# A change to a kernel

A Trainium2 kernel in raw Bass. Each change is traced through the code before it is run; then its result is given, and at the end why.

## The inputs

From the reference program:

~~~python
kernel_name = 'mk_flamingo_gated_d1_seqx_r8_94e512'
~~~

The reference program's inputs, by name, type and shape:

~~~text
x: float32 [16, 128, 128]
ctx_768: float32 [16, 120, 96]
g_xattn: float32 [1]
g_ffn: float32 [1]
L0_xattn_ln1_g: float32 [128]
L0_xattn_ln1_b: float32 [128]
L0_xattn_ln2_g: float32 [96]
L0_xattn_ln2_b: float32 [96]
L0_xattn_Wq: float32 [128, 128]
L0_xattn_bq: float32 [128]
L0_xattn_Wk: float32 [96, 128]
L0_xattn_bk: float32 [128]
L0_xattn_Wv: float32 [96, 128]
L0_xattn_bv: float32 [128]
L0_xattn_Wo: float32 [128, 128]
L0_xattn_bo: float32 [128]
L0_ffn_wqkv: float32 [2, 128, 1536]
L0_ffn_q_scale: float32 [2, 64]
L0_ffn_k_scale: float32 [2, 64]
L0_ffn_wo: float32 [2, 512, 128]
L0_ffn_ln_g: float32 [2, 128]
L0_ffn_ln_b: float32 [2, 128]
L0_ffn_w1: float32 [2, 128, 682]
L0_ffn_b1: float32 [2, 682]
L0_ffn_w2: float32 [2, 341, 128]
L0_ffn_b2: float32 [2, 128]
~~~

## The kernel

This version passes the check below. Parts that the changes do not touch are left out, as marked.

~~~python
from contextlib import ExitStack
import numpy as np
import concourse.bass as bass
from concourse import mybir
F32 = mybir.dt.float32
F32R = mybir.dt.float32r
ALU = mybir.AluOpType
ACT = mybir.ActivationFunctionType
AX = mybir.AxisListType
B, N, D = 16, 128, 128
NC, DC = 120, 96
HEADS, DH, W = 8, 64, 64
INNER = HEADS * DH
PAIRS = HEADS // 2
DEPTH = 2
HID = int(D * 4 * 2 / 3)
CH = [(0, 128), (128, 128), (256, HID - 256)]
GB = 4
NG = B // GB
XB = 2
NX = B // XB
ALL = DEPTH * B
KC = DC + 1
EPS = 1e-5
FAR = 1e30
LN_SCALE = 2.0 ** 16
LN_BACK = 8.0 * float(np.log(2.0))
# ... lines 28 to 46 left out
def build(nc, x, ctx_768, g_xattn, g_ffn, ln1_g, ln1_b, ln2_g, ln2_b, Wq, bq, Wk, bk, Wv, bv, Wo, bo,
          wqkv, q_scale, k_scale, wo, ln_g, ln_b, w1, b1, w2, b2, rot, mask, ident, out):
    ctx = ExitStack()
    with ctx:
        def sb(name, shape, dt=F32):
            return ctx.enter_context(nc.sbuf_tensor(name, shape, dt))
        def sem(name):
            return ctx.enter_context(nc.semaphore(name))
        def sem2(name):
            return [sem(name + "0"), sem(name + "1")]
        def sb2(name, shape, dt=F32):
            return [sb(name + "0", shape, dt), sb(name + "1", shape, dt)]
# ... lines 59 to 118 left out
        ps = ctx.enter_context(nc.psum_tensor("ps", [128, 8, 512], F32))
        QB, KB, VB, TQ, TK, SA, SB, OB = range(8)
        Y, DEV, VAR = slice(0, N), slice(N, 2 * N), slice(2 * N, 3 * N)
# ... lines 122 to 130 left out
        x_st, x_rs, x_z, x_zc, x_zT, x_cT, x_1T, x_c1T = (
            sem(n) for n in ("x_st", "x_rs", "x_z", "x_zc", "x_zT", "x_cT", "x_1T", "x_c1T"))
        x_t_ps, x_t, x_v_ps, x_v, x_s, x_nm, x_p, x_ri = (
            sem(n) for n in ("x_t_ps", "x_t", "x_v_ps", "x_v", "x_s", "x_nm", "x_p", "x_ri"))
        x_pT_ps, x_pT, x_y_ps, x_res, x_st2, x_rs2, x_z2, x_T2, x_out = (
            sem(n) for n in ("x_pT_ps", "x_pT", "x_y_ps", "x_res", "x_st2", "x_rs2", "x_z2", "x_T2", "x_out"))
# ... lines 137 to 140 left out
        tq_done, tk_done, aq_done, ak_done, mk_done = (sem(n) for n in ("tq_done", "tk_done", "aq_done", "ak_done", "mk_done"))
        qT_ps, kT_ps, qT_ready, kT_ready, v_ready = (sem(n) for n in ("qT_ps", "kT_ps", "qT_ready", "kT_ready", "v_ready"))
        s_ps = sem("s_ps")
        nm_done, p_done, ri_ready, pn_ready, pt_ps, pt_ready = (
            sem2(n) for n in ("nm_done", "p_done", "ri_ready", "pn_ready", "pt_ps", "pt_ready"))
        o_ps, oT_ready, y_ps, x_upd = (sem(n) for n in ("o_ps", "oT_ready", "y_ps", "x_upd"))
        m_ps, d2_ready, var_ps, lnl_done, rstd_ready, hn_ready = (
            sem(n) for n in ("m_ps", "d2_ready", "var_ps", "lnl_done", "rstd_ready", "hn_ready"))
        ha_ps, hg_ps, gl_ready, u_ready = (
            [sem(f"{n}{c}") for c in range(3)] for n in ("ha_ps", "hg_ps", "gl_ready", "u_ready"))
        f_acc, f_upd, fh_hi, fh_lo, f_T, f_out, stored = (
            sem(n) for n in ("f_acc", "f_upd", "fh_hi", "fh_lo", "f_T", "f_out", "stored"))
        class Batch:
            def __init__(self, i):
                self.i = i
                self.j = i % 2
                self.layer = i // B
                self.b = i % B
        class Step:
            def __init__(self, n):
                self.n = n
            def at(self, d):
                return Batch(self.n + d)
            def on(self, d):
                return 0 <= self.n + d < ALL
            def pair(self, d):
                i = self.n + d
                return i // XB if 0 <= i < B and i % XB == XB - 1 else None
            def group(self, d):
                i = self.n + d
                return i // GB if 0 <= i < ALL and i % GB == GB - 1 else None
        FIRST, LAST = -16, ALL + 4
        def pipeline(step, before={}):
            for n in range(FIRST, LAST + 1):
                before.get(n, lambda: None)()
                step(Step(n))
        def passed(eng, s, value):
            if value > 0:
                eng.wait_ge(s, value)
        def apart(s, value, k):
            nc.vector.wait_ge(s, value)
            nc.vector.memset(mark_v[:, k:k + 1], 0.0)
        def h_of(b):
            return xs[:, bass.ds(b, 1), 0:N].rearrange("p o n -> p (o n)")
        def halves(t, b, nb):
            return t[0:64, bass.ds(b, nb), 0:N], t[64:128, bass.ds(b, nb), 1:N + 1]
        def wcols(layer, part):
            return slice((layer * 3 + part) * INNER, (layer * 3 + part + 1) * INNER)
        XCH = ((0, 2), (2, 4), (4, 8), (8, 16))
        CCH = ((0, 2), (2, 8), (8, 16))
        @block.sync
        def _(sp):
            def rows(t, src, ch):
                return t[:, ch[0]:ch[1], :], src[ch[0]:ch[1]].rearrange("b n d -> n b d")
# ... lines 195 to 222 left out
        def _(pool):
# ... lines 224 to 228 left out
            T = nc.gpsimd.tensor_tensor
            def tables_(l):
                pool.wait_ge(ld_small, 16 * 4)
                T(ctab[:, l, :, :], rott[:, 0:2, :], qks[:, l, :, :], ALU.mult).then_inc(tab_done, 1)
                for u in range(2):
                    T(stab[:, l, :, u * 32:u * 32 + 32], rott[:, 2:4, u * 32:u * 32 + 32],
                      qks[:, l, :, (1 - u) * 32:(1 - u) * 32 + 32], ALU.mult).then_inc(tab_done, 1)
            def weights_low(layer, k):
                part = (1, 0, 2)[k]
                pool.wait_ge(whi_done, layer * 3 + k + 1)
                T(wqkv_lo[:, wcols(layer, part)], raw_flat[:, wcols(layer, part)], wqkv_hi[:, wcols(layer, part)].bitcast(F32),
                  ALU.subtract).then_inc(wlo_done, 1)
            def context_normed(p):
                pool.wait_ge(x_rs, 3 * p + 3)
                for i in range(XB):
                    b = p * XB + i
                    nc.gpsimd.tensor_scalar(ct[:, b, :], ct[:, b, :], mv[0:NC, p, XB + i, 0:1], r1[0:NC, p, XB + i:XB + i + 1],
                                            ALU.subtract, ALU.mult).then_inc(x_zc, 1)
            def token_low(p):
                pool.wait_ge(xh_hi, p + 1)
                at = slice(p * XB, p * XB + XB)
                T(h_lo[:, at, :], xs[:, at, 0:N], h_hi[:, at, :].bitcast(F32), ALU.subtract).then_inc(xh_lo, 1)
            def group_low(g):
                pool.wait_ge(fh_hi, g + 1)
                at = slice(g * GB, g * GB + GB)
                T(h_lo[:, at, :], xs[:, at, 0:N], h_hi[:, at, :].bitcast(F32), ALU.subtract).then_inc(fh_lo, 1)
            def normalise(m, a):
                pool.wait_ge(ri_ready[a], m.i + 1)
                T(pp[m.j][:, a, :, :], pp[m.j][:, a, :, :],
                  pri[m.j][:, a * 4:a * 4 + 4].unsqueeze(2).to_broadcast([128, PAIRS, 128]), ALU.mult).then_inc(pn_ready[a], 1)
            def rotate(m, s):
                part = slice(s * INNER, (s + 1) * INNER)
                pool.wait_ge((tq_done, tk_done)[s], m.i + 1)
                T(cs[m.j][:, part], cs[m.j][:, part], sn[m.j][:, part], ALU.add).then_inc((aq_done, ak_done)[s], 1)
            def unit_k(m):
                k = cs[m.j][:, INNER:2 * INNER].rearrange("p (h d) -> p h d", d=DH)
                pool.wait_ge(ak_done, m.i + 1)
                pool.wait_ge(r_ready, m.i + 1)
                T(k, k, rr[m.j][:, HEADS:2 * HEADS].unsqueeze(2).to_broadcast([128, HEADS, DH]), ALU.mult).then_inc(mk_done, 1)
            def clamped(m):
                pool.wait_ge(redq_done, m.i + 1)
                pool.wait_ge(redk_done, m.i + 1)
                nc.gpsimd.tensor_scalar(ssc[m.j][:], ss[m.j][:], 1e-24, None, ALU.max).then_inc(ss_ready, 1)
            def step(s):
                if s.pair(13) is not None:
                    context_normed(s.pair(13))
                if s.on(3):
                    rotate(s.at(3), 1)
                if s.on(1):
                    normalise(s.at(1), 1)
                if s.on(3):
                    clamped(s.at(3))
                if s.on(1):
                    normalise(s.at(1), 0)
                if s.group(-5) is not None and s.group(-5) < NG:
                    group_low(s.group(-5))
                if s.pair(6) is not None:
                    token_low(s.pair(6))
                if s.on(3):
                    unit_k(s.at(3))
                    rotate(s.at(3), 0)
            tables_(0)
            pipeline(step, before={-9: lambda: weights_low(0, 0), -7: lambda: weights_low(0, 1), -5: lambda: weights_low(0, 2),
                                   -3: lambda: tables_(1), 2: lambda: weights_low(1, 0), 3: lambda: weights_low(1, 1),
                                   4: lambda: weights_low(1, 2)})
        @block.tensor
        def _(pe):
            mm, tr = nc.tensor.matmul, nc.tensor.transpose
            def pairs_by(i):
                return min(max((i + 1) // XB, 0), NX)
            def groups_by(i):
                return min(max((i + 1) // GB, 0), 2 * NG)
            def weights_turned():
                pe.wait_ge(ld_id, 16)
                pe.wait_ge(ld_xw, 16 * 4)
                tr(ps[:, OB, 0:D], wq_s[:], idn[:])
                tr(ps[:, OB, D:D + DC], wk_s[:], idn[0:DC, 0:DC])
                tr(ps[:, OB, D + KC:D + KC + DC], wv_s[:], idn[0:DC, 0:DC]).then_inc(wT_ps, 1)
            def weights_folded():
                pe.wait_ge(wT_done, 2)
                pe.wait_ge(ld_cols, 16 * 7)
                pe.wait_ge(ld_b, 16)
                wk_, wv_ = wT[:, D:D + KC], wT[:, D + KC:D + 2 * KC]
                mm(ps[:, TQ, 0:KC], wT[:, 0:D], wk_, start=True, stop=True)
                mm(ps[0:KC, TQ, KC:KC + 1], wk_, cols[:, 4:5], start=True, stop=True)
                mm(ps[0:KC, TQ, D:2 * D], wv_, wo_s[:], start=True, stop=False)
                mm(ps[0:KC, TQ, D:2 * D], hot[:], bo_s[:], start=False, stop=True).then_inc(fold_ps, 1)
            def bias_fold():
                pe.wait_ge(ld_ffn, 16 * 7)
                for l in range(DEPTH):
                    for s in range(2):
                        for c, (o, m) in enumerate(CH):
                            k = l * 6 + s * 3 + c
                            last = mm(ps[0:m, OB, k:k + 1], w1_raw[:, l, s * HID + o:s * HID + o + m], lgb[:, 1, l:l + 1],
                                      start=True, stop=True)
                last.then_inc(b1_ps, 1)
            def qkv(m, part):
                whi, wlo = wqkv_hi[:, wcols(m.layer, part)], wqkv_lo[:, wcols(m.layer, part)]
                hi, lo = h_hi[:, m.b, :], h_lo[:, m.b, :]
                mm(ps[:, part, :], hi, whi, start=True, stop=False)
                mm(ps[:, part, :], hi, wlo, start=False, stop=False)
                mm(ps[:, part, :], lo, whi, start=False, stop=True).then_inc((q_ps, k_ps, v_ps)[part], 1)
            def project_k(m):
                if m.b == 0:
                    pe.wait_ge(wlo_done, 3 * m.layer + 1)
                if m.layer == 0 and m.b % XB == 0:
                    pe.wait_ge(xh_lo, m.b // XB + 1)
                if m.layer == 1 and m.b % GB == 0:
                    pe.wait_ge(fh_lo, m.b // GB + 1)
                passed(pe, tk_done, m.i)
                if m.i <= B:
                    passed(pe, x_res, XB * pairs_by(m.i + 3))
                qkv(m, 1)
            def project_q(m):
                if m.b == 0:
                    pe.wait_ge(wlo_done, 3 * m.layer + 2)
                passed(pe, tq_done, m.i)
                if m.i <= B:
                    passed(pe, x_1T, pairs_by(m.i + 5))
                passed(pe, f_upd, 2 * groups_by(m.i - 6))
                qkv(m, 0)
            def project_v(m):
                if m.b == 0:
                    pe.wait_ge(wlo_done, 3 * m.layer + 3)
                passed(pe, v_ready, m.i)
                if m.i <= B:
                    passed(pe, x_t, pairs_by(m.i + 7))
                passed(pe, u_ready[2], groups_by(m.i - 3))
                qkv(m, 2)
            def tokens_T(p):
                n = p * XB + XB - 1 - 9
                pe.wait_ge(x_z, XB * p + XB)
                passed(pe, tq_done, n + 4)
                passed(pe, x_1T, p)
                passed(pe, f_upd, 2 * groups_by(n - 2))
                for i in range(XB):
                    last = tr(ps[:, QB, i * 128:i * 128 + 128], zx[:, p * XB + i, :], idn[:])
                last.then_inc(x_zT, 1)
            def context_T(p):
                n = p * XB + XB - 1 - 8
                pe.wait_ge(x_zc, XB * p + XB)
                passed(pe, nm_done[1], n + 2)
                passed(pe, x_pT, p)
                for i in range(XB):
                    last = tr(ps[0:DC, SB, i * NC:(i + 1) * NC], ct[:, p * XB + i, :], idn[0:NC, 0:NC])
                last.then_inc(x_cT, 1)
            def query_in(p):
                n = p * XB + XB - 1 - 8
                if p == 0:
                    pe.wait_ge(fold_done, 3)
                pe.wait_ge(x_1T, p + 1)
                passed(pe, v_ready, n + 1)
                passed(pe, x_t, p)
                passed(pe, gl_ready[1], groups_by(n - 2))
                mm(ps[0:KC, VB, 0:XB * N], mq[:], x1T[:], start=True, stop=True).then_inc(x_t_ps, 1)
            def context_scores(p):
                n = p * XB + XB - 1 - 8
                pe.wait_ge(x_t, p + 1)
                pe.wait_ge(x_c1T, p + 1)
                passed(pe, u_ready[1], groups_by(n - 2))
                for i in range(XB):
                    last = mm(ps[:, SB, i * NC:(i + 1) * NC], xtT[:, i, :], c1T[:, i, :], start=True, stop=True)
                last.then_inc(x_s, 1)
            def values_in(p):
                n = p * XB + XB - 1 - 8
                passed(pe, kT_ready, n + 3)
                passed(pe, x_out, 2 * p)
                passed(pe, u_ready[0], groups_by(n - 2))
                for i in range(XB):
                    last = mm(ps[0:NC, TK, i * D:(i + 1) * D], c1T[:, i, :], wvo[:], start=True, stop=True)
                last.then_inc(x_v_ps, 1)
            def probs_T(p):
                pe.wait_ge(x_p, XB * p + XB)
                for i in range(XB):
                    last = tr(ps[0:NC, SB, i * N:(i + 1) * N], xp[:, i, :], idn[:])
                last.then_inc(x_pT_ps, 1)
            def mix(p):
                n = p * XB + XB - 1 - 8
                pe.wait_ge(x_pT, p + 1)
                pe.wait_ge(x_v, p + 1)
                passed(pe, tk_done, n + 5)
                for i in range(XB):
                    last = mm(ps[:, KB, i * D:(i + 1) * D], xpT[:, i, :], xv[:, i, :], start=True, stop=True)
                last.then_inc(x_y_ps, 1)
            def out_T(p):
                n = p * XB + XB - 1 - 8
                pe.wait_ge(x_z2, XB * p + XB)
                passed(pe, pt_ready[1], n + 2)
                passed(pe, x_v, p + 1)
                for i in range(XB):
                    last = tr(ps[:, TK, i * N:(i + 1) * N], zo[:, i, :], idn[:])
                last.then_inc(x_T2, 1)
            def rows_q(m):
                pe.wait_ge(aq_done, m.i + 1)
                passed(pe, pt_ready[0], m.i - 1)
                passed(pe, gl_ready[0], groups_by(m.i - 4))
                for c in range(PAIRS):
                    last = tr(ps[:, TQ, c * 128:(c + 1) * 128], cs[m.j][:, c * 128:(c + 1) * 128], idn[:])
                last.then_inc(qT_ps, 1)
            def rows_k(m):
                pe.wait_ge(mk_done, m.i + 1)
                passed(pe, pt_ready[1], m.i - 1)
                if m.i < B:
                    passed(pe, x_out, 2 * pairs_by(m.i + 5))
                passed(pe, u_ready[0], groups_by(m.i - 4))
                for c in range(PAIRS):
                    last = tr(ps[:, TK, c * 128:(c + 1) * 128], cs[m.j][:, INNER + c * 128:INNER + (c + 1) * 128], idn[:])
                last.then_inc(kT_ps, 1)
            def scores_(m):
                pe.wait_ge(qT_ready, m.i + 1)
                pe.wait_ge(kT_ready, m.i + 1)
                passed(pe, nm_done[0], m.i)
                passed(pe, nm_done[1], m.i)
                if m.i < B:
                    passed(pe, x_pT, pairs_by(m.i + 6))
                passed(pe, u_ready[1], groups_by(m.i - 4))
                passed(pe, f_out, groups_by(m.i - 7) - NG)
                for c in range(PAIRS):
                    for a in range(2):
                        r = slice(a * 64, a * 64 + 64)
                        last = mm(ps[:, SA + a, c * 128:(c + 1) * 128], qT[m.j][r, c, :], kT[m.j][r, c, :], start=True, stop=True)
                last.then_inc(s_ps, 1)
            def weights_T(m, a):
                pe.wait_ge(pn_ready[a], m.i + 1)
                passed(pe, (qT_ready, kT_ready)[a], min(m.i + 2, ALL))
                if a == 1 and m.i < B:
                    passed(pe, x_v, pairs_by(m.i + 7))
                for c in range(PAIRS):
                    last = tr(ps[:, TQ + a, c * 128:(c + 1) * 128], pp[m.j][:, a, c, :], idn[:])
                last.then_inc(pt_ps[a], 1)
            def attend(m):
                passed(pe, hn_ready, m.i)
                if m.i == 0:
                    pe.wait_ge(b1_done, 3)
                pe.wait_ge(v_ready, m.i + 1)
                pe.wait_ge(pt_ready[0], m.i + 1)
                pe.wait_ge(pt_ready[1], m.i + 1)
                for c in range(PAIRS):
                    for a in range(2):
                        h = 2 * c + a
                        last = mm(ps[a * 64:a * 64 + 64, OB, c * 128:(c + 1) * 128], vv[m.j][:, h * DH:(h + 1) * DH],
                                  pT[m.j][:, a, c, :], start=True, stop=True)
                last.then_inc(o_ps, 1)
            def out_proj(m):
                if m.i == 0:
                    pe.wait_ge(ld_out, 16 * 4)
                pe.wait_ge(oT_ready, m.i + 1)
                for c in range(PAIRS):
                    last = mm(ps[:, OB, Y], wo_raw[:, m.layer, c, :], oT[m.j][:, c, :], start=(c == 0), stop=(c == PAIRS - 1))
                last.then_inc(y_ps, 1)
            def deviation(m):
                if m.i == 0:
                    pe.wait_ge(cen_ok, 1)
                pe.wait_ge(x_upd, 2 * m.i + 2)
                mm(ps[:, OB, DEV], cen[:], h_of(m.b), start=True, stop=True).then_inc(m_ps, 1)
            def variance(m):
                pe.wait_ge(d2_ready, m.i + 1)
                mm(ps[:, OB, VAR], ones[:], dsq[:], start=True, stop=True).then_inc(var_ps, 1)
            def hidden(g, c, s, bank):
                o, m = CH[c]
                layer, b = g // NG, (g % NG) * GB
                hg = hn[:, b:b + GB, :].rearrange("p b n -> p (b n)")
                mm(ps[0:m, bank, :], w1g[:, layer, s * HID + o:s * HID + o + m], hg, start=True, stop=True).then_inc(
                    (ha_ps, hg_ps)[s][c], 1)
            def gate_in_1(g):
                n = g * GB + GB - 1 + 2
                if g % NG == 0:
                    pe.wait_ge(layer_w1, g // NG + 1)
                pe.wait_ge(hn_ready, GB * g + GB)
                pe.wait_ge(v_ready, min(n + 1, ALL))
                hidden(g, 1, 1, VB)
            def value_in_0(g):
                n = g * GB + GB - 1 + 2
                pe.wait_ge(pt_ready[1], min(n + 1, ALL))
                passed(pe, x_out, 2 * pairs_by(n + 7))
                hidden(g, 0, 0, TK)
            def gate_in_0(g):
                n = g * GB + GB - 1 + 2
                pe.wait_ge(pt_ready[0], min(n + 1, ALL))
                hidden(g, 0, 1, TQ)
            def value_in_1(g):
                n = g * GB + GB - 1 + 2
                pe.wait_ge(nm_done[1], min(n + 2, ALL))
                passed(pe, x_c1T, pairs_by(n + 8))
                passed(pe, f_out, groups_by(n - 6) - NG)
                hidden(g, 1, 0, SB)
            def gate_in_2(g):
                n = g * GB + GB - 1 + 2
                pe.wait_ge(tq_done, min(n + 4, ALL))
                passed(pe, x_1T, pairs_by(n + 8))
                hidden(g, 2, 1, QB)
            def value_in_2(g):
                n = g * GB + GB - 1 + 2
                pe.wait_ge(gl_ready[1], g + 1)
                passed(pe, x_t, pairs_by(n + 8))
                hidden(g, 2, 0, VB)
            def back(g, c):
                o, m = CH[c]
                pe.wait_ge(u_ready[c], g + 1)
                if c == 0:
                    pe.wait_ge(gl_ready[2], g + 1)
                mm(ps[:, QB, :], w2_raw[0:m, g // NG, c, :], uu[0:m, c, :], start=(c == 0), stop=(c == 2)).then_inc(f_acc, 1)
            def final_T(g):
                n = g * GB + GB - 1 + 5
                pe.wait_ge(f_upd, 2 * g + 2)
                pe.wait_ge(nm_done[1], min(n + 2, ALL))
                passed(pe, u_ready[1], groups_by(n - 2))
                passed(pe, f_out, g - NG)
                for i in range(GB):
                    last = tr(ps[:, SB, i * 128:(i + 1) * 128], stg[:, i, :], idn[:])
                last.then_inc(f_T, 1)
            def step(s):
                p8, g2, g5 = s.pair(8), s.group(-2), s.group(-5)
                if p8 is not None:
                    context_T(p8)
                if g2 is not None:
                    gate_in_1(g2)
                    value_in_0(g2)
                    gate_in_0(g2)
                if p8 is not None:
                    query_in(p8)
                if g2 is not None:
                    value_in_1(g2)
                    gate_in_2(g2)
                    value_in_2(g2)
                if s.on(2):
                    rows_k(s.at(2))
                if g5 is not None and g5 >= NG:
                    final_T(g5)
                if g2 is not None:
                    back(g2, 0)
                if s.on(2):
                    rows_q(s.at(2))
                if p8 is not None:
                    context_scores(p8)
                if s.on(0):
                    out_proj(s.at(0))
                if g2 is not None:
                    back(g2, 1)
                if p8 is not None:
                    values_in(p8)
                if s.pair(9) is not None:
                    tokens_T(s.pair(9))
                if g2 is not None:
                    back(g2, 2)
                if s.on(1):
                    project_v(s.at(1))
                if p8 is not None:
                    probs_T(p8)
                if s.on(0):
                    deviation(s.at(0))
                if s.on(1):
                    weights_T(s.at(1), 1)
                if p8 is not None:
                    mix(p8)
                if s.on(0):
                    variance(s.at(0))
                if s.on(2):
                    scores_(s.at(2))
                if s.on(1):
                    weights_T(s.at(1), 0)
                if s.on(4):
                    project_q(s.at(4))
                if p8 is not None:
                    out_T(p8)
                if s.on(5):
                    project_k(s.at(5))
                if s.on(1):
                    attend(s.at(1))
            weights_turned()
            weights_folded()
            pipeline(step, before={-5: bias_fold})
        @block.scalar
        def _(act):
            A = nc.scalar.activation
            act.dma_start(wk_s[:], Wk).then_inc(ld_xw, 16)
            act.dma_start(wv_s[:], Wv).then_inc(ld_xw, 16)
            for k, v in enumerate((ln1_g, ln1_b, ln2_g, ln2_b, bq)):
                n = v.shape[0]
                act.dma_start(cols[0:n, k:k + 1], v.rearrange("(p o) -> p o", o=1)).then_inc(ld_cols, 16)
            act.dma_start(wT[:, D + DC:D + KC], bk.rearrange("(p o) -> p o", o=1)).then_inc(ld_cols, 16)
            act.dma_start(wT[:, D + KC + DC:D + 2 * KC], bv.rearrange("(p o) -> p o", o=1)).then_inc(ld_cols, 16)
            act.dma_start(bo_s[:], bo.rearrange("(o d) -> o d", o=1)).then_inc(ld_b, 16)
            act.dma_start(gates[:, 0:1], g_xattn.rearrange("(o d) -> o d", o=1).partition_broadcast(128)).then_inc(ld_gate, 16)
            act.dma_start(gates[:, 1:2], g_ffn.rearrange("(o d) -> o d", o=1).partition_broadcast(128)).then_inc(ld_gate, 16)
            act.wait_ge(ld_gate, 16 * 2)
            A(tg[:], gates[:], ACT.Tanh).then_inc(tanh_done, 1)
            nc.scalar.preload_act_table_set("natural_log_exp_and_others")
            act.wait_ge(cst_v, 9)
            def weights_high(layer, k):
                part = (1, 0, 2)[k]
                act.wait_ge(ld_w[layer], 16)
                A(wqkv_hi[:, wcols(layer, part)], raw_flat[:, wcols(layer, part)], ACT.Copy).then_inc(whi_done, 1)
            def norms(p):
                act.wait_ge(x_st, 8 * p + 8)
                A(lnv[:, p, 0:XB], mv[:, p, 0:XB, 1], ACT.Ln, bias=eps2t[:], scale=1.0 + EPS).then_inc(x_rs, 1)
                A(lnv[0:NC, p, XB:2 * XB], mv[0:NC, p, XB:2 * XB, 1], ACT.Ln, bias=epst[0:NC, :]).then_inc(x_rs, 1)
                act.wait_ge(x_rs, 3 * p + 2)
                A(r1[:, p, :], lnv[:, p, :], ACT.Exp, scale=-0.5).then_inc(x_rs, 1)
            def tokens_affine(p):
                act.wait_ge(x_zT, p + 1)
                A(x1T[:], ps[:, QB, 0:XB * N], ACT.Identity, scale=cols[:, 0:1], bias=cols[:, 1:2]).then_inc(x_1T, 1)
            def context_affine(p):
                act.wait_ge(x_cT, p + 1)
                A(c1T[0:DC, :, :].rearrange("p b n -> p (b n)"), ps[0:DC, SB, 0:XB * NC], ACT.Identity, scale=cols[0:DC, 2:3],
                  bias=cols[0:DC, 3:4]).then_inc(x_c1T, 1)
            def query_out(p):
                act.wait_ge(x_t_ps, p + 1)
                A(xtT[:].rearrange("p b n -> p (b n)"), ps[0:KC, VB, 0:XB * N], ACT.Identity, bias=mb[:]).then_inc(x_t, 1)
            def context_exps(p):
                act.wait_ge(x_nm, 2 * p + 2)
                for i in range(XB):
                    A(xp[:, i, :], ps[:, SB, i * NC:(i + 1) * NC], ACT.Exp, bias=nmb[:, i:i + 1], scale=float(D) ** -0.5,
                      accum_out=xsum[:, i:i + 1]).then_inc(x_p, 1)
            def values_out(p):
                act.wait_ge(x_v_ps, p + 1)
                A(xv[:].rearrange("p b n -> p (b n)"), ps[0:NC, TK, 0:XB * D], ACT.Copy).then_inc(x_v, 1)
            def probs_out(p):
                act.wait_ge(x_pT_ps, p + 1)
                A(xpT[:].rearrange("p b n -> p (b n)"), ps[0:NC, SB, 0:XB * N], ACT.Copy).then_inc(x_pT, 1)
            def norm_out(p):
                act.wait_ge(x_st2, 2 * XB * p + 2 * XB)
                A(lnv2[:], mv2[:, :, 1], ACT.Ln, bias=epst[:]).then_inc(x_rs2, 1)
                act.wait_ge(x_rs2, 2 * p + 1)
                A(r2[:], lnv2[:], ACT.Exp, scale=-0.5).then_inc(x_rs2, 1)
            def results(p):
                act.wait_ge(x_T2, p + 1)
                lo, hi = halves(xs, p * XB, XB)
                A(lo, ps[0:64, TK, 0:XB * N].rearrange("p (b n) -> p b n", b=XB), ACT.Copy).then_inc(x_out, 1)
                A(hi, ps[64:128, TK, 0:XB * N].rearrange("p (b n) -> p b n", b=XB), ACT.Copy).then_inc(x_out, 1)
            def squares(m, s):
                act.wait_ge((q_ps, k_ps)[s], m.i + 1)
                A(sqr[m.j][:, s * INNER:(s + 1) * INNER], ps[:, s, :], ACT.Square).then_inc((sqq_done, sqk_done)[s], 1)
            def lengths(m):
                act.wait_ge(ss_ready, m.i + 1)
                A(lns[m.j][:], ssc[m.j][:], ACT.Ln, scale=LN_SCALE).then_inc(ln_done, 1)
                act.wait_ge(ln_done, m.i + 1)
                A(rr[m.j][:], lns[m.j][:], ACT.Exp, scale=-0.5, bias=backt[:]).then_inc(r_ready, 1)
            def weights(m, a):
                act.wait_ge(nm_done[a], m.i + 1)
                for c in range(PAIRS):
                    A(pp[m.j][:, a, c, :], pp[m.j][:, a, c, :], ACT.Exp, bias=nm[m.j][:, a * 4 + c:a * 4 + c + 1],
                      scale=-1.0, accum_out=psum_[m.j][:, a * 4 + c:a * 4 + c + 1]).then_inc(p_done[a], 1)
            def weights_out(m, a):
                act.wait_ge(pt_ps[a], m.i + 1)
                A(pT[m.j][:, a, :, :].rearrange("p c n -> p (c n)"), ps[:, TQ + a, :], ACT.Copy).then_inc(pt_ready[a], 1)
            def heads_out(m):
                act.wait_ge(o_ps, m.i + 1)
                A(oT[m.j][:].rearrange("p c n -> p (c n)"), ps[:, OB, :], ACT.Copy).then_inc(oT_ready, 1)
            def q_rows(m):
                act.wait_ge(qT_ps, m.i + 1)
                A(qT[m.j][:].rearrange("p c n -> p (c n)"), ps[:, TQ, :], ACT.Copy).then_inc(qT_ready, 1)
            def dev_square(m):
                act.wait_ge(m_ps, m.i + 1)
                A(dsq[:], ps[:, OB, DEV], ACT.Square).then_inc(d2_ready, 1)
            def dev_rstd(m):
                act.wait_ge(var_ps, m.i + 1)
                A(lnl[:], ps[:, OB, VAR], ACT.Ln, bias=epst[:]).then_inc(lnl_done, 1)
                act.wait_ge(lnl_done, m.i + 1)
                A(rstd[:], lnl[:], ACT.Exp, scale=-0.5).then_inc(rstd_ready, 1)
            def gelu(g, c, bank):
                o, m = CH[c]
                act.wait_ge(hg_ps[c], g + 1)
                A(gl[0:m, c, :], ps[0:m, bank, :], ACT.Gelu, bias=b1_all[0:m, g // NG, 3 + c:4 + c]).then_inc(gl_ready[c], 1)
            def step(s):
                p8, g2 = s.pair(8), s.group(-2)
                if s.on(1):
                    weights(s.at(1), 1)
                if g2 is not None:
                    nc.scalar.preload_act_table_set("gelu_and_others")
                    gelu(g2, 1, VB)
                if p8 is not None:
                    context_affine(p8)
                if s.on(0):
                    heads_out(s.at(0))
                if g2 is not None:
                    gelu(g2, 0, TQ)
                if p8 is not None:
                    query_out(p8)
                if g2 is not None:
                    gelu(g2, 2, QB)
                    nc.scalar.preload_act_table_set("natural_log_exp_and_others")
                if s.on(1):
                    weights(s.at(1), 0)
                if s.on(4):
# ... lines 714 to 740 left out
            def first_high():
                for k in range(3):
                    weights_high(0, k)
# ... lines 744 to 746 left out
        def _(dve):
            V = nc.vector
# ... lines 749 to 757 left out
            def row(t, b):
                return t[:, bass.ds(b, 1), :].rearrange("p o d -> p (o d)")
# ... lines 760 to 774 left out
            def normed(p):
                dve.wait_ge(x_rs, 3 * p + 3)
                for i in range(XB):
                    V.tensor_scalar(zx[:, p * XB + i, :], row(xt, p * XB + i), mv[:, p, i, 0:1], r1[:, p, i:i + 1],
                                    ALU.subtract, ALU.mult).then_inc(x_z, 1)
            def turned():
                dve.wait_ge(wT_ps, 1)
                V.tensor_copy(wT[:, 0:D + DC], ps[:, OB, 0:D + DC]).then_inc(wT_done, 1)
                V.tensor_copy(wT[:, D + KC:D + KC + DC], ps[:, OB, D + KC:D + KC + DC]).then_inc(wT_done, 1)
            def folded():
                dve.wait_ge(tanh_done, 1)
                dve.wait_ge(fold_ps, 1)
                V.tensor_copy(mq[:], ps[:, TQ, 0:KC]).then_inc(fold_done, 1)
                V.tensor_copy(mb[:], ps[0:KC, TQ, KC:KC + 1]).then_inc(fold_done, 1)
                V.tensor_scalar(wvo[:], ps[0:KC, TQ, D:2 * D], tg[0:KC, 0:1], None, ALU.mult).then_inc(fold_done, 1)
            def centring():
                V.tensor_tensor(cen[:], idn[:], ones[:], ALU.subtract).then_inc(cen_ok, 1)
            def maxima(p):
                dve.wait_ge(x_s, p + 1)
                V.tensor_reduce(nmx[:], ps[:, SB, 0:XB * NC].rearrange("p (b n) -> p b n", b=XB), AX.X, ALU.max).then_inc(x_nm, 1)
                dve.wait_ge(x_nm, 2 * p + 1)
                V.tensor_scalar(nmb[:], nmx[:], -float(D) ** -0.5, None, ALU.mult).then_inc(x_nm, 1)
            def context_sums(p):
                dve.wait_ge(x_p, XB * p + XB)
                V.reciprocal(xri[:], xsum[:]).then_inc(x_ri, 1)
            def residual(p):
                dve.wait_ge(x_ri, p + 1)
                dve.wait_ge(x_y_ps, p + 1)
                for i in range(XB):
                    V.scalar_tensor_tensor(out=row(xt, p * XB + i), in0=ps[:, KB, i * D:(i + 1) * D], scalar=xri[:, i:i + 1],
                                           in1=row(xt, p * XB + i), op0=ALU.mult, op1=ALU.add).then_inc(x_res, 1)
                apart(x_res, XB * p + XB, 3)
                for i in range(XB):
                    V.bn_stats(bst2[:, i, :], row(xt, p * XB + i)).then_inc(x_st2, 1)
                apart(x_st2, 2 * XB * p + XB, 4)
                for i in range(XB):
                    V.bn_aggr(mv2[:, i, :], bst2[:, i, :]).then_inc(x_st2, 1)
            def stack_in(p):
                dve.wait_ge(x_rs2, 2 * p + 2)
                for i in range(XB):
                    V.tensor_scalar(zo[:, i, :], row(xt, p * XB + i), mv2[:, i, 0:1], r2[:, i:i + 1],
                                    ALU.subtract, ALU.mult).then_inc(x_z2, 1)
            def token_high(p):
                dve.wait_ge(x_out, 2 * p + 2)
                at = slice(p * XB, p * XB + XB)
                V.tensor_copy(h_hi[:, at, :], xs[:, at, 0:N]).then_inc(xh_hi, 1)
            def group_high(g):
                dve.wait_ge(f_upd, 2 * g + 2)
                at = slice(g * GB, g * GB + GB)
                V.tensor_copy(h_hi[:, at, :], xs[:, at, 0:N]).then_inc(fh_hi, 1)
            def bias_sum():
                dve.wait_ge(ld_b1, 16 * 12)
                dve.wait_ge(b1_ps, 1)
                for c, (o, m) in enumerate(CH):
                    V.tensor_tensor(b1_all[0:m, :, c::3], ps[0:m, OB, 0:12].rearrange("p (l s c) -> p l s c", l=2, s=2)[:, :, :, c],
                                    b1_raw[0:m, :, c::3], ALU.add).then_inc(b1_done, 1)
            def w1_in():
                dve.wait_ge(ld_ffn, 16 * 7)
                for l in range(DEPTH):
                    V.tensor_scalar(w1g[:, l, :], w1_raw[:, l, :], lgb[:, 0, l:l + 1], None, ALU.mult).then_inc(layer_w1, 1)
            def heads(t, s):
                return t[:, s * INNER:(s + 1) * INNER].rearrange("p (h d) -> p h d", d=DH)
            def turns(m, s):
                if m.b == 0:
                    dve.wait_ge(tab_done, 3 * m.layer + 3)
                dve.wait_ge((sqq_done, sqk_done)[s], m.i + 1)
                if s == 1:
                    passed(dve, kT_ps, m.i - 1)
                x_, done = ps[:, QB + s, :].rearrange("p (h d) -> p h d", d=DH), (tq_done, tk_done)[s]
                V.tensor_tensor(heads(cs[m.j], s), x_, ctab[:, m.layer, s, :].unsqueeze(1).to_broadcast([128, HEADS, DH]), ALU.mult)
                for u in range(2):
                    o_, i_ = slice(u * 32, u * 32 + 32), slice(32 - u * 32, 64 - u * 32)
                    last = V.tensor_tensor(heads(sn[m.j], s)[:, :, o_], x_[:, :, i_],
                                           stab[:, m.layer, s, o_].unsqueeze(1).to_broadcast([128, HEADS, 32]), ALU.mult)
                last.then_inc(done, 1)
            def squared(m, s):
                dve.wait_ge((sqq_done, sqk_done)[s], m.i + 1)
                V.tensor_reduce(ss[m.j][:, s * HEADS:(s + 1) * HEADS], heads(sqr[m.j], s), AX.X, ALU.add).then_inc(
                    (redq_done, redk_done)[s], 1)
            def maxima_(m, a):
                if m.i == 0:
                    dve.wait_ge(ld_small, 16 * 4)
                dve.wait_ge(r_ready, m.i + 1)
                apart(s_ps, m.i + 1, a)
                for c in range(PAIRS):
                    h = 2 * c + a
                    last = V.tensor_tensor_reduce(out=pp[m.j][:, a, c, :], in0=ps[:, SA + a, c * 128:(c + 1) * 128], in1=msk[:],
                                                  scale=rr[m.j][:, h:h + 1], scalar=3e38, op0=ALU.add, op1=ALU.min,
                                                  accum_out=nm[m.j][:, a * 4 + c:a * 4 + c + 1])
                last.then_inc(nm_done[a], 1)
            def inverse(m, a):
                dve.wait_ge(p_done[a], PAIRS * m.i + PAIRS)
                V.reciprocal(pri[m.j][:, a * 4:a * 4 + 4], psum_[m.j][:, a * 4:a * 4 + 4]).then_inc(ri_ready[a], 1)
            def k_rows(m):
                dve.wait_ge(kT_ps, m.i + 1)
                V.tensor_copy(kT[m.j][:].rearrange("p c n -> p (c n)"), ps[:, TK, :]).then_inc(kT_ready, 1)
            def v_rows(m):
                dve.wait_ge(v_ps, m.i + 1)
                V.tensor_copy(vv[m.j][:], ps[:, VB, :]).then_inc(v_ready, 1)
            def attn_residual(m):
                dve.wait_ge(y_ps, m.i + 1)
                for t, q in zip(halves(xs, m.b, 1), (0, 64)):
                    t = t.rearrange("p o n -> p (o n)")
                    V.tensor_tensor(t, ps[q:q + 64, OB, Y], t, ALU.add).then_inc(x_upd, 1)
            def normed_h(m):
                dve.wait_ge(rstd_ready, m.i + 1)
                V.tensor_tensor(hn[:, m.b, :], ps[:, OB, DEV], rstd[:], ALU.mult).then_inc(hn_ready, 1)
            def gate(g, c, bank):
                o, m = CH[c]
                dve.wait_ge(gl_ready[c], g + 1)
                dve.wait_ge(ha_ps[c], g + 1)
                V.scalar_tensor_tensor(out=uu[0:m, c, :], in0=ps[0:m, bank, :], scalar=b1_all[0:m, g // NG, c:c + 1],
                                       in1=gl[0:m, c, :], op0=ALU.add, op1=ALU.mult).then_inc(u_ready[c], 1)
            def update(g):
                layer, b = g // NG, (g % NG) * GB
                dve.wait_ge(f_acc, 3 * g + 3)
                for t, q in zip(halves(xs, b, GB), (0, 64)):
                    V.scalar_tensor_tensor(out=t if layer == 0 else stg[q:q + 64, :, :],
                                           in0=ps[q:q + 64, QB, :].rearrange("p (b n) -> p b n", b=GB),
                                           scalar=lgb[q:q + 64, 2, layer:layer + 1], in1=t, op0=ALU.add, op1=ALU.add).then_inc(f_upd, 1)
            def result(g):
                dve.wait_ge(f_T, g - NG + 1)
                b = (g - NG) * GB
                V.scalar_tensor_tensor(out=xt[:, b:b + GB, :], in0=ps[:, SB, :].rearrange("p (b n) -> p b n", b=GB),
                                       scalar=tg[:, 1:2], in1=xt[:, b:b + GB, :], op0=ALU.mult, op1=ALU.add).then_inc(f_out, 1)
            def step(s):
                p8, g2, g5, g6 = s.pair(8), s.group(-2), s.group(-5), s.group(-6)
                if s.on(1):
                    maxima_(s.at(1), 1)
                    maxima_(s.at(1), 0)
                if s.on(3):
                    turns(s.at(3), 0)
                if g6 is not None and g6 < NG:
                    group_high(g6)
                if g2 is not None:
                    gate(g2, 0, TK)
                if s.on(1):
                    inverse(s.at(1), 1)
                if g2 is not None:
                    gate(g2, 1, SB)
                if s.on(3):
                    squared(s.at(3), 0)
                if s.on(2):
                    k_rows(s.at(2))
                if g2 is not None:
                    gate(g2, 2, VB)
                if p8 is not None:
                    maxima(p8)
                if s.pair(6) is not None:
                    token_high(s.pair(6))
                if s.on(0):
                    attn_residual(s.at(0))
                if s.pair(17) is not None:
                    stats(s.pair(17))
                if s.pair(14) is not None:
                    normed(s.pair(14))
                if s.on(1):
                    inverse(s.at(1), 0)
                if g5 is not None and g5 >= NG:
                    result(g5)
                if s.on(4):
                    turns(s.at(4), 1)
                    squared(s.at(4), 1)
                if p8 is not None:
                    context_sums(p8)
                if g2 is not None:
                    update(g2)
                if p8 is not None:
                    residual(p8)
                if s.on(1):
                    v_rows(s.at(1))
                if s.on(0):
                    normed_h(s.at(0))
                if p8 is not None:
                    stack_in(p8)
            def early():
                dve.wait_ge(ld_id, 16)
                dve.wait_ge(cst_v, 9)
                centring()
                turned()
            pipeline(step, before={-12: early, -9: folded, -4: bias_sum, -2: w1_in})
_INS = ["x", "ctx_768", "g_xattn", "g_ffn"] + ["L0_xattn_" + n for n in (
    "ln1_g", "ln1_b", "ln2_g", "ln2_b", "Wq", "bq", "Wk", "bk", "Wv", "bv", "Wo", "bo")] + ["L0_ffn_" + n for n in (
    "wqkv", "q_scale", "k_scale", "wo", "ln_g", "ln_b", "w1", "b1", "w2", "b2")]
def kernel(**inputs):
    import concourse.bacc as _bacc
    from concourse.bass_utils import run_bass_kernel_spmd as _run
    nc = _bacc.Bacc("TRN2", target_bir_lowering=False, num_devices=1)
    given = {n: np.ascontiguousarray(inputs[n]) for n in _INS}
    given |= dict(zip(("rot_table", "window_masks", "identity"), tables()))
    arrays, args = {}, []
    for name, a in given.items():
        arrays[f"in_{name}_dram"] = a
        args.append(nc.dram_tensor(f"in_{name}_dram", a.shape, mybir.dt.from_np(a.dtype), kind="ExternalInput").ap())
    args.append(nc.dram_tensor("out_0_dram", (B, N, D), F32, kind="ExternalOutput").ap())
    build(nc, *args)
    r = _run(nc, [arrays], core_ids=[0])
    return r.results[0]["out_0_dram"]
~~~

## The check

Each version is built for the chip and then run in the instruction-level simulator with its race detector on. The run must end, and the outputs must be finite and agree with the reference within bounds. A version can fail by a data race, a semaphore race, a deadlock, NaN or inf, wrong values, a read of memory that it has not written, or a refusal by the build. The simulator fills memory that was never written with NaN and refuses most reads of bytes that still belong to an earlier tile.

## Change 1, to the kernel above

~~~diff
--- before.py
+++ after.py
@@ -352,8 +352,8 @@
                     pe.wait_ge(wlo_done, 3 * m.layer + 3)
                 passed(pe, v_ready, m.i)
                 if m.i <= B:
-                    passed(pe, x_t, pairs_by(m.i + 7))
-                passed(pe, u_ready[2], groups_by(m.i - 3))
+                    passed(pe, x_t, pairs_by(m.i + 6))
+                passed(pe, u_ready[2], groups_by(m.i - 4))
                 qkv(m, 2)
             def tokens_T(p):
                 n = p * XB + XB - 1 - 9
@@ -377,7 +377,7 @@
                 if p == 0:
                     pe.wait_ge(fold_done, 3)
                 pe.wait_ge(x_1T, p + 1)
-                passed(pe, v_ready, n + 1)
+                passed(pe, v_ready, n + 2)
                 passed(pe, x_t, p)
                 passed(pe, gl_ready[1], groups_by(n - 2))
                 mm(ps[0:KC, VB, 0:XB * N], mq[:], x1T[:], start=True, stop=True).then_inc(x_t_ps, 1)
@@ -495,7 +495,7 @@
                 if g % NG == 0:
                     pe.wait_ge(layer_w1, g // NG + 1)
                 pe.wait_ge(hn_ready, GB * g + GB)
-                pe.wait_ge(v_ready, min(n + 1, ALL))
+                pe.wait_ge(v_ready, min(n + 2, ALL))
                 hidden(g, 1, 1, VB)
             def value_in_0(g):
                 n = g * GB + GB - 1 + 2
@@ -571,8 +571,6 @@
                     tokens_T(s.pair(9))
                 if g2 is not None:
                     back(g2, 2)
-                if s.on(1):
-                    project_v(s.at(1))
                 if p8 is not None:
                     probs_T(p8)
                 if s.on(0):
@@ -587,10 +585,12 @@
                     scores_(s.at(2))
                 if s.on(1):
                     weights_T(s.at(1), 0)
+                if p8 is not None:
+                    out_T(p8)
+                if s.on(2):
+                    project_v(s.at(2))
                 if s.on(4):
                     project_q(s.at(4))
-                if p8 is not None:
-                    out_T(p8)
                 if s.on(5):
                     project_k(s.at(5))
                 if s.on(1):
@@ -941,12 +941,11 @@
                     update(g2)
                 if p8 is not None:
                     residual(p8)
-                if s.on(1):
-                    v_rows(s.at(1))
+                    stack_in(p8)
+                if s.on(2):
+                    v_rows(s.at(2))
                 if s.on(0):
                     normed_h(s.at(0))
-                if p8 is not None:
-                    stack_in(p8)
             def early():
                 dve.wait_ge(ld_id, 16)
                 dve.wait_ge(cst_v, 9)
~~~

### Trace

1. The diff, hunk by hunk.
 - `project_v`: two thresholds change, `x_t` to `pairs_by(m.i + 6)` and `u_ready[2]` to `groups_by(m.i - 4)`. It writes bank VB.
 - `query_in`: `v_ready` goes from `n + 1` to `n + 2`. It writes VB.
 - `gate_in_1`: `v_ready` goes from `min(n + 1, ALL)` to `min(n + 2, ALL)`. It writes VB.
 - PE `step`: `project_v(s.at(1))` leaves its place after `back(g2, 2)`.
 - PE `step`: after `weights_T(s.at(1), 0)` come `out_T(p8)` (bank TK), `project_v(s.at(2))`, then `project_q`.
 - DVE `step`: `stack_in(p8)` moves ahead of `v_rows`, which becomes `v_rows(s.at(2))`. Buffers are `zo` and `vv`.

2. `project_v` on VB: does each threshold name every earlier tenant? Batch m now runs in step n = m-2.
 - Its `query_in` predecessor in that step has n+8 = m+6, and `pairs_by(i)` is `(i+1)//2`.
 - First trip, m=0, n=-2: pairs ran at n=-7, -5 and -3, so three are needed; `pairs_by(6)` = 3.
 - m=1, n=-1: pair 3 is issued earlier in the same step; `pairs_by(7)` = 4.
 - m=9, n=7: pair 7 is the last; `pairs_by(15)` = 8. Later m clamp at 8, and the guard `m.i <= B` drops a wait that PE has already met.
 - Group tenants use n-2 = m-4. For g=0, n=5, m=7: `groups_by(3)` = 1, so `gate(0, 2, VB)` has read VB first. For m=6, `groups_by(2)` = 0, and no group has run.
 - g=6 is at n=29, m=31: `groups_by(27)` = 7, which includes g=6.
 - The previous projection is covered by `passed(pe, v_ready, m.i)`, since `v_rows(m-1)` brings the count to m.

3. `query_in` and `gate_in_1`: are they protected from the V projection that now runs one batch further ahead?
 - Before step n the last projection is m=n+1, from step n-1, and its `v_rows` makes `v_ready` equal n+2.
 - `query_in` at n=-1 waits for 1, covering m=0 from step -2. At n=-3 the value -1 is skipped, and VB has no projection yet. At n=7 it waits for 9, which is m=8.
 - `gate_in_1` for g=0 (n=5) waits for 7, which is m=6. For g=7 (n=33) it waits for `min(35, 32)` = 32, the final count.
 - `value_in_2` follows `gate_in_1` on PE with `gl_ready[1]` and `x_t` waits. No new V projection falls between them, because `project_v` is later in the step.
 - The changed thresholds match the shift, so no bank overlap on VB follows.

4. `vv` has two buffers, and V is now produced two steps ahead. Can `v_rows(n+2)` overwrite `vv[n%2]` while `attend(n)` reads it?
 - `attend(n)` is issued at the end of step n-1 with `.then_inc(o_ps, 1)`; `heads_out(n)` waits for that, and `out_proj(n)` in step n has `pe.wait_ge(oT_ready, m.i + 1)`.
 - That wait precedes `project_v(n+2)` on PE, and `v_rows` waits `v_ps, m.i + 1`. The reads are therefore finished by a semaphore chain, not by issue order alone.
 - `attend(n+1)` in step n reads the other buffer, and its `v_ready` threshold n+2 was met by step n-1.
 - With n=0: `v_rows(2)` writes `vv[0]`, `attend(0)` ran in step -1, and `attend(1)` reads `vv[1]`.

5. Operands of the earlier projection: are they written yet?
 - `project_k(m)` runs in step m-5 and has waited for `xh_lo` or `fh_lo`; `project_v(m)` is three steps later on the same engine.
 - For weights, m=0 waits `wlo_done` 3, from `weights_low(0, 2)` before Pool step -5. m=16 in step 14 waits 6, from before Pool step 4.
 - Layer 1's `group_high(0)` is in step 9 and rewrites batches 0 to 3; their last V reader is m=3 in step 1. Moving V earlier only widens that gap.

6. `out_T` now precedes `project_q`. Is TK free, and is the data there?
 - `pe.wait_ge(x_z2, XB * p + XB)` covers `zo`, and `x_v` covers the context values. `pt_ready[1]` at n+2 covers the transposed weights of batch n+1, issued earlier in the step.
 - `rows_k(n+2)` left TK earlier, and `weights_T(n+1, 1)` waited for its `kT_ready`.
 - `project_q` writes QB, a different bank, so `results` may read TK beside it.

7. Does the new PE order wait in a circle with the new DVE order? Take an odd n with `p8` set.
 - PE: `mix`, `variance`, `scores_(n+2)`, `weights_T(n+1,0)`, `out_T`, `project_v(n+2)`, `project_q(n+4)`, `project_k(n+5)`, `attend(n+1)`.
 - DVE: `residual`, `stack_in`, `v_rows(n+2)`, `normed_h(n)`. `out_T` needs `stack_in`, and `v_rows` needs the later `project_v`. With `stack_in` still behind `v_rows` this would have been a cycle; the last hunk puts it in front.
 - `residual` needs `x_y_ps` from `mix`, before `out_T`. `turns(n+4, 1)`, earlier on DVE, needs K from step n-1. `update` needs `back`, also earlier.
 - `normed_h(n)` is now held by a later projection. Its next waiter is `attend(n+1)` through `passed(pe, hn_ready, m.i)`, after `project_v`. Nothing between `variance` and `project_v` waits for `hn_ready`.
 - `weights_T(n+1,0)` needs `pn_ready[0]`: `inverse(n+1,0)` on DVE stands before `residual`, and `normalise` on Pool follows it. This branch holds no cycle.

8. ACT: `stack_in` needs `x_rs2` from `norm_out(p8)`, and `out_T` now blocks `project_q(n+4)`. Could ACT wait for `q_ps` of n+4 before `norm_out`?
 - That order would be a circle: `norm_out`, `stack_in`, `out_T`, `project_q`, `squares(n+4, 0)`, `norm_out`.
 - The ACT step after `if s.on(4):` is left out, so the place of `norm_out` relative to the Q squares is not visible.
 - `turns(s.at(4), 1)` in mid-step on DVE needs K squares of batch n+4, so that `on(4)` line may well be the K squares. `project_k(n+4)` is in step n-1 and closes that reading. The Q squares of n+4 are first needed by `turns(s.at(3), 0)` in step n+1, so they may stand at the end. No printed line shows the circle.

9. `stack_in` directly behind `residual`: is there a stale read?
 - `dve.wait_ge(x_rs2, 2 * p + 2)` follows `norm_out`, which waits `x_st2` at `2 * XB * p + 2 * XB`, so `mv2` and `r2` are complete. The `xt` rows precede through `apart(x_res, ...)`.
 - `zo` from pair p-1 was read by `out_T` two steps back on PE; `x_y_ps` of this pair, awaited in `residual`, comes from a later PE matmul, and matmuls complete in program order, as the Trainium skill states in "TensorE: Matmul & The Clock Gate".

10. Ends of the pipeline: `project_v(s.at(2))` and `v_rows(s.at(2))` both use `on(2)`, giving steps -2 to 29 and 32 pairs. The counts match, and nothing is left waiting.

11. Weighing: the riskiest new access is the write of VB one step earlier, closed by `pairs_by(m.i + 6)`, `groups_by(m.i - 4)` and the raised `v_ready` thresholds. The rewrite of `vv` is closed by `oT_ready` ahead of `v_ps`. The remaining risk is a hang through the unseen ACT order. On the printed lines the version is expected to pass.

Verdict before the run: it passes the check (chance of passing: 79 in 100).

### Result

The version passed the check.

## Why change 1 passed

A near version deadlocked:

~~~text
DeadlockException: Deadlock detected!
simulate(): machine quiescent with 22 timeline(s) still parked — deadlock:
  core 0 I-180: parked on SemWait { wait: SyncWait { sync_type: semaphore, id: 184, ant_name: Some("ri_ready1"), wait_mode: sem_ge_imm, wait_value: Some(2), wait_reg: None }, receive_overhead_ns: 35 }
  core 0 I-3768: parked on SemWait { wait: SyncWait { sync_type: semaphore, id: 158, ant_name: Some("q_ps"), wait_mode: sem_ge_imm, wait_value: Some(4), wait_reg: None }, receive_overhead_ns: 8 }
[cut]
~~~

From that version to this one:

~~~diff
--- before.py
+++ after.py
@@ -942,10 +942,9 @@
                 if p8 is not None:
                     residual(p8)
+                    stack_in(p8)
                 if s.on(2):
                     v_rows(s.at(2))
                 if s.on(0):
                     normed_h(s.at(0))
-                if p8 is not None:
-                    stack_in(p8)
             def early():
                 dve.wait_ge(ld_id, 16)
~~~

The place most likely to break is the tail of the DVE step. On PE, `out_T(p8)` now stands before `project_v(s.at(2))`, and `out_T` waits `pe.wait_ge(x_z2, XB * p + XB)`, which only `stack_in` raises. The line that keeps this acyclic is `stack_in(p8)` directly behind `residual(p8)`, ahead of `v_rows(s.at(2))`.

In the near version `stack_in` stood after `v_rows`. `v_rows` waits for `v_ps` from `project_v`, `project_v` is queued behind `out_T`, and `out_T` waits for `stack_in`, which is queued behind `v_rows`.

The first step with both a pair and a V batch is n = -1, with pair 3 and batch 1. The message fits it. `q_ps` at 4 is the Q square of batch 3, whose `project_q` comes after `out_T` in that step. `ri_ready1` at 2 is Pool's `normalise` of batch 1, whose `inverse` is in DVE step 0, behind the blocked `v_rows`. The printed part of the message does not name the PE and DVE pair, but by the queue order and waits those two are the likely core. The rule comes from the code's queue order and waits.

VB is kept safe by the shifted thresholds: `pairs_by(m.i + 6)`, `groups_by(m.i - 4)`, and `v_ready` at `n + 2`.

On a chip. No chip run of this version is shown, and a pass in the simulator leaves that open.

The trace in hindsight. Step 7 decided it: "With `stack_in` still behind `v_rows` this would have been a cycle" is what the near version's run shows. Recounted: pairs 3, 4 and 8 for m = 0, 1 and 9; groups 1 and 7 for m = 7 and 31; `v_ready` 1, 9, 7 and 32; 32 V batches over steps -2 to 29.

Step 8 rested on left-out ACT lines, with "may stand at the end" as a guess. The pass settles that the ACT order closes no circle in the simulator. Step 11 named the VB write as the riskiest access, though the near version's failure lay in the wait order of step 7.

To carry over. When a producer and its consumer swap places with another pair on one engine's queue, follow each wait across to the other engine and check that the two queues take the matching operations in compatible order, starting at the first step where both occur.
